# A change to a kernel

A Trainium2 kernel in raw Bass. Each change is traced through the code before it is run; then its result is given, and at the end why.

## The inputs

The reference program's inputs, by name, type and shape:

~~~text
x: float32 [32, 128, 128]
ctx_1024: float32 [32, 77, 128]
L0_attn_Wq: float32 [1024, 128]
L0_attn_Wk: float32 [1024, 128]
L0_attn_Wv: float32 [1024, 128]
L0_attn_Wg: float32 [8, 128]
L0_attn_bg: float32 [8]
L0_attn_Wdl: float32 [96, 128]
L0_attn_Lparam: float32 [8, 12]
L0_attn_Wo: float32 [128, 1024]
L0_attn_ln_g: float32 [128]
L0_attn_ln_b: float32 [128]
L0_xattn_Wq: float32 [128, 128]
L0_xattn_bq: float32 [128]
L0_xattn_Wk: float32 [128, 128]
L0_xattn_bk: float32 [128]
L0_xattn_Wv: float32 [128, 128]
L0_xattn_bv: float32 [128]
L0_xattn_Wo: float32 [128, 128]
L0_xattn_bo: float32 [128]
L0_ffn_norm_weight: float32 [128]
L0_ffn_gate_w: float32 [8, 128]
L0_ffn_w1: float32 [8, 256, 128]
L0_ffn_b1: float32 [8, 256]
L0_ffn_w2: float32 [8, 128, 256]
L0_ffn_b2: float32 [8, 128]
L1_attn_Wqkv: float32 [384, 128]
L1_attn_Wout: float32 [128, 128]
L1_attn_Wpos: float32 [16, 4]
L1_attn_coeffs: float32 [4, 101]
L1_xattn_ln_gamma: float32 [128]
L1_xattn_ln_beta: float32 [128]
L1_xattn_w_q: float32 [128, 1024]
L1_xattn_w_kv: float32 [128, 2048]
L1_xattn_w_out: float32 [1024, 128]
L1_xattn_b_out: float32 [128]
L1_xattn_gate: float32 [1]
L1_ffn_router_w: float32 [16, 128]
L1_ffn_gate_up_proj: float32 [16, 128, 256]
L1_ffn_down_proj: float32 [16, 128, 128]
L1_ffn_shared_gate_w: float32 [512, 128]
L1_ffn_shared_up_w: float32 [512, 128]
L1_ffn_shared_down_w: float32 [128, 512]
~~~

## The kernel

This version passes the check below. Parts that the changes do not touch are left out, as marked.

~~~python
from collections import namedtuple
from contextlib import ExitStack
import numpy as np
import concourse.bass as bass
from concourse import mybir
F32 = mybir.dt.float32
BF16 = mybir.dt.bfloat16
U32 = mybir.dt.uint32
I32 = mybir.dt.int32
ALU = mybir.AluOpType
ACT = mybir.ActivationFunctionType
AX = mybir.AxisListType
P = 128
BATCH = 32
T = 128
D = 128
M = 77
G = 4
# ... lines 19 to 34 left out
        self.engine, self.semaphore, self.i, self.per_group, self.links = engine, semaphore, i, per_group, 0
# ... lines 36 to 44 left out
class Core:
# ... lines 46 to 53 left out
        self.ident = self.sbuf("ident", [P, P])
# ... lines 55 to 57 left out
        self.bank = ctx.enter_context(nc.psum_tensor("bank", [P, 8, 512], F32))
    def sbuf(self, name, shape, dtype=F32):
        return self.ctx.enter_context(self.nc.sbuf_tensor(name, shape, dtype))
# ... lines 61 to 63 left out
    def semaphore(self, name):
# ... lines 65 to 78 left out
    def __init__(self, core, sbuf, name, eps=LN_EPS):
        self.core, self.nc, self.eps = core, core.nc, eps
# ... lines 81 to 110 left out
class Norm(Moments):
# ... lines 112 to 129 left out
    def xnT_by_scalar(self, act, i, bank):
        act.wait_ge(self.flipped, at(i, 1, 1))
        self.nc.scalar.copy(self.xnT[:, :], bank[:, :]).then_inc(self.xnT_ready, 1)
class Weights:
    def __init__(self, core):
        self.core, self.loads, self.landed, self.count = core, [], {}, {}
    def load(self, stage, name, shape, source, dtype=F32):
        if stage not in self.landed:
            self.landed[stage] = self.core.ctx.enter_context(self.core.nc.semaphore(f"{stage}_weights_landed"))
# ... lines 139 to 143 left out
    def start_loads(self, sp, wanted):
        for stage, tile, source in self.loads:
            if wanted(stage):
                sp.dma_start(tile[tuple(slice(None) for _ in tile.shape)], source).then_inc(self.landed[stage], 16)
H1 = 8
LEVELS = 8
TB = P // LEVELS
NB = T // TB
# ... lines 152 to 156 left out
PH = 2 * H1
# ... lines 158 to 173 left out
def level_constants():
    band = np.zeros((LEVELS, TB, 2 * T - TB), np.float32)
    for b in range(TB):
        for c in range(2 * T - TB):
            distance = b - (c - (T - TB))
# ... lines 179 to 182 left out
    own = np.tile(np.eye(TB, dtype=np.float32), (LEVELS, 1))
    return band.reshape(P, 2 * T - TB), upto, own
def decay_constants():
    row = np.arange(ROWS)
    copy, n, h = row // PH, row % PH // H1, row % H1
    of_batch = (n[:, None] == np.arange(2)[None, :]).astype(np.float32)
    of_head = (h[:, None] == np.arange(H1)[None, :]).astype(np.float32)
    sign = np.where(copy < PARTS, -1.0, np.where(row < KEY_ROW, 0.0, 1.0)).astype(np.float32)
    part = copy % 4
    before = np.stack([-(part >= 1).astype(np.float32), -(part >= 2).astype(np.float32)], axis=1)
    return np.concatenate([of_batch, of_head * sign[:, None], before], axis=1)
def stage1_weights(w, a):
    heads = "(h s) d -> s h d"
    w.s1_wq = w.load("s1_fold", "w_s1_q", [P, H1, D], a["s1_wq"].rearrange(heads, s=P))
    w.s1_wk = w.load("s1_fold", "w_s1_k", [P, H1, D], a["s1_wk"].rearrange(heads, s=P))
    w.s1_wv = w.load("s1_fold", "w_s1_v", [P, H1, D], a["s1_wv"].rearrange(heads, s=P))
    w.s1_woT = w.load("s1_fold", "w_s1_oT", [P, H1, D], a["s1_woT"].rearrange(heads, s=P))
# ... lines 200 to 203 left out
    w.band = w.load("s1", "w_band", [P, 2 * T - TB], a["band"])
    w.upto = w.load("s1_first", "w_upto", [P, T], a["upto"])
    w.own = w.load("s1", "w_own", [P, TB], a["own"])
    w.s1_rows = w.load("s1_first", "w_s1_rows", [ROWS, 2 + H1 + 2], a["s1_rows"])
def stage1(nc, core, w, a, scratch, bias_dram, waits, following):
    with ExitStack() as local:
        def sbuf(name, shape, dtype=F32):
            return local.enter_context(nc.sbuf_tensor(name, shape, dtype))
# ... lines 212 to 224 left out
        qk = sbuf("s1_qk", [P, H1, D])
        vo = sbuf("s1_vo", [P, H1, D])
        qT = sbuf("s1_qT", [P, 3, NB, H1, TB])
        v = sbuf("s1_v", [P, 3, H1 * D])
        raw = sbuf("s1_raw", [P, G, 1 + LEVELS, H1])
        pre = sbuf("s1_pre", [P, 1 + LEVELS, G, H1])
        log = sbuf("s1_log", [P, 1 + LEVELS, G, H1])
        rates = sbuf("s1_rates", [P, 2, COPIES, PH])
        soft = sbuf("s1_soft", [P, LEVELS, G, H1])
        lam = sbuf("s1_lam", [P, 2, NB, G, H1])
        level = sbuf("s1_level", [P, 2, NB, H1, TB])
# ... lines 236 to 245 left out
        sem = core.plain_semaphore
        constants_ready = sem("s1_constants_ready")
# ... lines 248 to 253 left out
        parts_ready = sem("s1_parts_ready")
        columns_ready = sem("s1_columns_ready")
        moving_ready = sem("s1_moving_ready")
# ... lines 257 to 263 stand in the diff
        rstd_ready = sem("s1_rstd_ready")
        shift_ready = sem("s1_shift_ready")
        xn_ready = sem("s1_xn_ready")
# ... lines 267 to 271 left out
        soft_ready = sem("s1_soft_ready")
        spilled = sem("s1_spilled")
        lam_landed = sem("s1_lam_landed")
# ... lines 275 to 292 left out
        bank = core.bank
        LEVEL, SCORE, OUT = 2, 4, 6
        waits.update(x_of=lambda engine, g: engine.wait_ge(x_ready, g + 1),
                     memory=lambda engine: engine.wait_ge(out_done, BATCH),
                     score_banks=lambda pe: pe.wait_ge(aT_ready, UNITS1),
# ... lines 298 to 303 stand in the diff
        reversed_bias = (w.s1_wv, w.s1_woT)
        place = {}
        def take(*user):
            place[user] = len(place)
# ... lines 308 to 313 stand in the diff
        def group_at(step, phase):
# ... lines 315 to 320 stand in the diff
                    take("decay", u)
            if 0 <= step + 1 < BATCH:
# ... lines 323 to 325 left out
            if group_at(step, TURN) is not None:
                take("xnT", group_at(step, TURN))
            if group_at(step, SMALLS) is not None:
                take("small", group_at(step, SMALLS))
            if group_at(step, SOFT) is not None:
                take("sums", group_at(step, SOFT))
# ... lines 332 to 339 left out
        def _(sp):
# ... lines 341 to 345 left out
            def rearrange_levels(g):
                sp.wait_ge(soft_ready, g + 1)
                if g:
                    sp.wait_ge(lam_landed, g * 16 * LEVELS)
                sp.dma_start(scratch[:, :, :], soft[:, :, :, :].rearrange("p l n h -> p l (n h)")).then_inc(spilled, 16)
# ... lines 351 to 359 stand in the diff
                sp.wait_ge(bias_spilled, 16)
                for k in range(2):
# ... lines 362 to 366 left out
            w.start_loads(sp, lambda stage: stage == "s1_fold")
# ... lines 368 to 387 left out
        def _(pool):
            def rstd_of(g):
                pool.wait_ge(moments_ready, g + 1)
                nc.gpsimd.tensor_tensor(variance[:, :], moments[:, g % 2, :, 1], core.eps[LN_EPS][:, :],
                                        ALU.add).then_inc(variance_ready, 1)
                pool.wait_ge(variance_ready, g + 1)
                if g >= 2:
                    pool.wait_ge(xn_ready, g - 1)
                nc.gpsimd.tensor_tensor(rstd[:, g % 2, :], variance[:, :], core.minus_half[:, :],
                                        ALU.pow).then_inc(rstd_ready, 1)
            def level_of(b):
                g, n = b // G, b % G
                pool.wait_ge(lam_landed, (g + 1) * 16 * LEVELS)
                if b >= 2:
                    pool.wait_ge(level_done, max(early_of(b - 2), late_of(b - 2)) + 1)
                nc.gpsimd.tensor_tensor(
                    level[:, b % 2, :, :, :],
                    lam[:, g % 2, :, n, :].unsqueeze(3).to_broadcast([P, NB, H1, TB]),
                    w.own[:, :].unsqueeze(1).unsqueeze(1).to_broadcast([P, NB, H1, TB]),
                    ALU.mult).then_inc(level_ready, 1)
            def operands_of(j):
                pool.wait_ge(parts_ready, j // 2 + 1)
                pool.wait_ge(w.landed["s1_first"], w.count["s1_first"])
# ... lines 411 to 413 left out
                shape = [KEY_ROW, NB, H1, TB]
                nc.gpsimd.tensor_tensor(
                    moving[rows, j % 2, :, :].rearrange("p f (a h b) -> p (f a) h b", h=H1, b=TB),
                    parts[rows, j % 2, :].rearrange("p (a b) -> p a b", b=TB).unsqueeze(2).to_broadcast(shape),
# ... lines 418 to 439 left out
            nc.gpsimd.memset(core.ident[:, :], 0.0).then_inc(constants_ready, 1)
            pool.wait_ge(constants_ready, 1)
            nc.gpsimd.affine_select(out=core.ident[:, :], in_=core.ident[:, :], compare_op=ALU.not_equal, fill=1.0, base=0,
# ... lines 443 to 450 stand in the diff
                    operands_of((step - OPERANDS) // 2)
                if group_at(step, G + 1) is not None:
                    rstd2_of(group_at(step, G + 1))
                if group_at(step, G + 2) is not None:
# ... lines 455 to 460 left out
        def _(act):
            def xn_of(g):
                act.wait_ge(shift_ready, g + 1)
                if g >= 3:
                    act.wait_ge(y_ready, G * (g - 2))
                for n in range(G):
                    last = nc.scalar.activation(xn[:, g % 3, n, :], core.x[:, g * G + n, :], ACT.Identity,
                                                bias=shift[:, g % 2, n:n + 1], scale=rstd[:, g % 2, n:n + 1])
                last.then_inc(xn_ready, 1)
# ... lines 470 to 478 left out
            def keep_q(b, c):
# ... lines 480 to 482 left out
                nc.scalar.copy(qT[:, b % 3, :, c * (H1 // 2):(c + 1) * (H1 // 2), :].rearrange("p a h b -> p h a b"),
                               bank[:, ring_bank("q", b, c), :].rearrange("p (h a b) -> p h a b", a=NB,
                                                                          b=TB)).then_inc(drained, 1)
            def keep_v(b, c):
# ... lines 487 to 489 left out
                nc.scalar.copy(v[:, b % 3, c * 512:(c + 1) * 512],
                               bank[:, ring_bank("v", b, c), :]).then_inc(drained, 1)
            def keep_xnT(g):
# ... lines 493 to 495 left out
                nc.scalar.copy(xnT[:, g % 3, :], bank[:, ring_bank("xnT", g), :]).then_inc(drained, 1)
            def keep_small(g):
# ... lines 498 to 500 left out
                nc.scalar.copy(raw[:, :, :, :].rearrange("p n l h -> p (n l h)"),
                               bank[:, ring_bank("small", g), 0:G * SMALL]).then_inc(drained, 1)
            def logs_of(g):
                act.wait_ge(magnitude_ready, g + 1)
                nc.scalar.activation(log[:, :, :, :], log[:, :, :, :], ACT.Exp).then_inc(exp_ready, 1)
                act.wait_ge(exp_ready, g + 1)
                nc.scalar.activation(log[:, :, :, :], log[:, :, :, :], ACT.Ln, bias=1.0).then_inc(log_ready, 1)
            def keep_sums(g):
                act.wait_ge(filled, place["sums", g] + 1)
                if g:
                    act.wait_ge(parts_ready, g)
                nc.scalar.copy(sums[:, :, :].rearrange("p j t -> p (j t)"),
# ... lines 513 to 519 stand in the diff
                nc.scalar.copy(by_head, bank[0:H, ring_bank("by_head", 0), 0:SPAN]).then_inc(drained, 1)
            def keep_bias(k):
# ... lines 522 to 527 stand in the diff
                    for u in units_of(step):
                        decay_of(u)
                    for u in units_of(step):
# ... lines 531 to 536 left out
                if group_at(step, TURN) is not None:
                    keep_xnT(group_at(step, TURN))
                if group_at(step, SMALLS) is not None:
# ... lines 540 to 555 stand in the diff
                    following.by_scalar(act, "keys")
                    following.by_scalar(act, "flip")
                if step == BATCH:
# ... lines 559 to 569 stand in the diff
                dve.wait_ge(x_landed[g % 2], (g // 2 + 1) * 16)
                for n in range(G):
                    last = nc.vector.bn_stats(stats[:, n, :], core.x[:, g * G + n, :])
                last.then_inc(stats_ready, 1)
                dve.wait_ge(stats_ready, g + 1)
                core.hold_vector()
                if g >= 2:
                    dve.wait_ge(shift_ready, g - 1)
                for n in range(G):
                    last = nc.vector.bn_aggr(moments[:, g % 2, n, :], stats[:, n, :])
                last.then_inc(moments_ready, 1)
            def shift_of(g):
                dve.wait_ge(rstd_ready, g + 1)
                if g >= 2:
                    dve.wait_ge(xn_ready, g - 1)
                nc.vector.scalar_tensor_tensor(shift[:, g % 2, :], moments[:, g % 2, :, 0], -1.0,
                                               rstd[:, g % 2, :], ALU.mult, ALU.mult).then_inc(shift_ready, 1)
            def magnitude_of(g):
                dve.wait_ge(drained, place["small", g] + 1)
                if g == 0:
                    dve.wait_ge(w.landed["s1_first"], w.count["s1_first"])
                nc.vector.tensor_tensor(
                    pre[:, :, :, :].rearrange("p l n h -> p n l h"), raw[:, :, :, :],
                    w.s1_bias[:, :].rearrange("p (l h) -> p l h", h=H1).unsqueeze(1).to_broadcast(
                        [P, G, 1 + LEVELS, H1]), ALU.add).then_inc(pre_ready, 1)
                dve.wait_ge(pre_ready, g + 1)
                nc.vector.scalar_tensor_tensor(log[:, :, :, :], pre[:, :, :, :], -1.0, pre[:, :, :, :], ALU.mult,
                                               ALU.min).then_inc(magnitude_ready, 1)
            def soft_of(g):
                dve.wait_ge(log_ready, g + 1)
# ... lines 600 to 605 stand in the diff
                    last = nc.vector.scalar_tensor_tensor(
                        rates[:, j, :, :], pre[:, 0, n, :].rearrange("p n h -> p (n h)").unsqueeze(1).to_broadcast(shape),
# ... lines 608 to 615 stand in the diff
                    rows = slice(0, KEY_ROW)
                    for early, to in ((True, TH), (False, T)):
                        nc.vector.tensor_copy(columns_of(rows, k, early),
                                              of_batch[rows, :].unsqueeze(2).to_broadcast([KEY_ROW, 2, to]))
                    rows = slice(KEY_ROW, ROWS)
                    nc.vector.tensor_copy(
                        moving[rows, k, :, :].rearrange("p f (a h b) -> p (f a) h b", h=H1, b=TB),
                        of_head[rows, :].unsqueeze(1).unsqueeze(3).to_broadcast(
                            [ROWS - KEY_ROW, NB, H1, TB])).then_inc(rows_ready, 1)
# ... lines 625 to 637 left out
            def columns_of_keys(j):
                dve.wait_ge(parts_ready, j // 2 + 1)
                if j >= 2:
                    dve.wait_ge(filled, place["decay", late_of(2 * j - 3)] + 1)
                rows = slice(KEY_ROW, ROWS)
                for early, to in ((True, TH), (False, T)):
                    shape = [ROWS - KEY_ROW, 2, to]
                    last = nc.vector.tensor_tensor(
                        columns_of(rows, j % 2, early), parts[rows, j % 2, 0:to].unsqueeze(1).to_broadcast(shape),
                        of_batch[rows, :].unsqueeze(2).to_broadcast(shape), ALU.mult)
                last.then_inc(columns_ready, 1)
# ... lines 649 to 655 left out
            def product(b, u, into, rows, t):
                return nc.vector.tensor_tensor(
                    aT[into, b % 2, :, t].rearrange("p h (a b) -> p a h b", b=TB),
                    bank[rows, SCORE + u % 2, :].rearrange("p (a h b) -> p a h b", h=H1, b=TB),
                    weight[rows, u % 2, :].rearrange("p (a h b) -> p a h b", h=H1, b=TB), ALU.mult)
# ... lines 661 to 699 left out
            for step in range(FIRST, LAST):
                if group_at(step, G + 2) is not None:
                    z_of(group_at(step, G + 2))
                if 0 <= step < BATCH:
                    for u in units_of(step):
                        weight_of(u)
                if 2 <= step <= BATCH + 1:
# ... lines 707 to 729 stand in the diff
                if step == BATCH - 4:
                    following.by_vector(dve, "norm")
        @block.tensor
        def _(pe):
            def fill(*user):
                if place[user] >= len(RINGED):
                    pe.wait_ge(drained, place[user] - len(RINGED) + 1)
                return ring_bank(*user)
# ... lines 738 to 744 stand in the diff
            def flip_xn(g):
                into = fill("xnT", g)
                if g == 0:
                    pe.wait_ge(constants_ready, 2)
                pe.wait_ge(xn_ready, g + 1)
                for n in range(G):
                    last = nc.tensor.transpose(bank[:, into, n * T:(n + 1) * T], xn[:, g % 3, n, :],
                                               core.ident[:, :])
                last.then_inc(filled, 1)
            def small_of(g):
                into = fill("small", g)
                if g == 0:
                    pe.wait_ge(w.landed["s1_first"], w.count["s1_first"])
# ... lines 758 to 767 left out
                                            rates[:, j, :, :].rearrange("p r c -> p (r c)"), w.upto[:, :],
                                            start=True, stop=True)
                last.then_inc(filled, 1)
# ... lines 771 to 782 stand in the diff
            def logdecay_of(u, into):
                b = batch_of(u)
                j, n = b // 2, b % 2
# ... lines 786 to 797 left out
            def level_part(b, u, a, rows, **position):
                start = T - TB - TB * a
                c = a % (NB // 2)
                return nc.tensor.matmul(
                    bank[rows, LEVEL + u % 2, c * H1 * TB:(c + 1) * H1 * TB],
# ... lines 803 to 843 left out
            def filters():
                into = fill("filtered", 0)
                pe.wait_ge(w.landed["bias"], w.count["bias"])
# ... lines 847 to 853 left out
            def flip_bias(k):
                into = fill("bias", k)
                pe.wait_ge(bias_landed, 32)
                half, first = k // 2, 4 * (k % 2)
# ... lines 858 to 863 stand in the diff
                    for u in units_of(step):
                        level_of(u)
# ... lines 866 to 877 left out
                if group_at(step, TURN) is not None:
                    flip_xn(group_at(step, TURN))
                if group_at(step, SMALLS) is not None:
# ... lines 881 to 891 stand in the diff
                    head_bias()
                if 0 <= step - BIAS < 4:
# ... lines 894 to 906 left out
class Softmax:
    def __init__(self, core, sbuf, name, keys, bias=None, shares=False):
        self.core, self.nc, self.keys, self.bias, self.shares = core, core.nc, keys, bias, shares
# ... lines 910 to 926 left out
    def lower_by_vector(self, dve, i, u):
# ... lines 928 to 935 left out
        if self.bias is None:
# ... lines 937 to 951 left out
    def banks_read(self):
        return self.lowered if self.bias is None else self.biased
# ... lines 954 to 967 left out
    def flip_by_tensor(self, pe, i, u, norm=None):
        nc = self.nc
        pe.wait_ge(self.share_ready if self.shares else self.exp_ready, at(i, U, u + 1))
        for q in (2 * u, 2 * u + 1):
            pe.wait_ge(self.pT_ready, at(i, QUADS, max(q - 1, 0)))
            if norm is not None and q == 2 * NORM_FLIP:
                pe.wait_ge(norm.xnT_ready, at(i + 1, 1, 1))
            for j in range(4):
                last = nc.tensor.transpose(self.core.bank[0:self.keys, FLIP + q % 2, j * T:(j + 1) * T],
                                           self.p[:, u % 2, 4 * (q % 2) + j, :], self.core.ident[:, :])
# ... lines 978 to 1003 left out
def narrow_attention(nc, core, w, s, t, before, stack, ctxT_dram=None, bias=None):
# ... lines 1005 to 1008 left out
    def sbuf(name, shape, dtype=F32):
        return stack.enter_context(nc.sbuf_tensor(s + name, shape, dtype))
# ... lines 1011 to 1027 left out
    def x_at(b, count=1):
# ... lines 1029 to 1034 left out
    sem = core.plain_semaphore
# ... lines 1036 to 1062 left out
    bank = core.bank
# ... lines 1064 to 1073 left out
    for step in range(BATCH + 1):
# ... lines 1075 to 1102 left out
    def by_gpsimd(pool, piece, following=None):
        def rstd_of(g):
            pool.wait_ge(moments_ready, g + 1)
            if g and not cross:
                pool.wait_ge(xn_ready, G * g)
            nc.gpsimd.tensor_scalar(minus_mean[:, :], moments[:, :, 0], -1.0, 0.0, ALU.mult,
                                    ALU.add).then_inc(minus_mean_ready, 1)
            nc.gpsimd.tensor_tensor(variance[:, :], moments[:, :, 1], core.eps[LN_EPS][:, :],
                                    ALU.add).then_inc(variance_ready, 1)
            pool.wait_ge(variance_ready, g + 1)
            nc.gpsimd.tensor_tensor(rstd[:, :], variance[:, :], core.minus_half[:, :],
                                    ALU.pow).then_inc(rstd_ready, 1)
            pool.wait_ge(minus_mean_ready, g + 1)
            pool.wait_ge(rstd_ready, g + 1)
            nc.gpsimd.tensor_tensor(shift[:, :], minus_mean[:, :], rstd[:, :], ALU.mult).then_inc(shift_ready, 1)
# ... lines 1118 to 1137 left out
        if piece == "norm":
            pool.wait_ge(w.landed[s], w.count[s])
# ... lines 1140 to 1180 left out
    def by_scalar(act, piece, following=None):
        def xn_of(g, batches=range(G)):
            act.wait_ge(shift_ready, g + 1)
            if g:
                act.wait_ge(filled, place["xn", g - 1] + 1)
            for n in batches:
                nc.scalar.activation(xn[:, n, :], x_at(g * G + n)[:, 0, :], ACT.Identity,
                                     bias=shift[:, n:n + 1],
                                     scale=rstd[:, n:n + 1]).then_inc(xn_ready, 1)
        def keep_xnT(g):
            act.wait_ge(filled, place["xn", g] + 1)
            nc.scalar.copy(xnT[:, :], bank[:, flip_bank("xn", g), :]).then_inc(drained, 1)
        def keep_k(g):
# ... lines 1194 to 1199 left out
            else:
                nc.scalar.copy(out, into).then_inc(drained, 1)
# ... lines 1202 to 1234 left out
        def keep_bias():
            act.wait_ge(filled, place["bias", 0] + 1)
            nc.scalar.copy(bo[:, :], bank[:, flip_bank("bias", 0), 0:D]).then_inc(drained, 1)
# ... lines 1238 to 1240 left out
        if piece == "keys":
            act.wait_ge(w.landed[s], w.count[s])
# ... lines 1243 to 1254 left out
        for step in range(BATCH + 1):
# ... lines 1256 to 1283 left out
    def by_vector(dve, piece, following=None):
        def moments_of(g):
            before.x_of(dve, g)
            for n in range(G):
                last = nc.vector.bn_stats(stats[:, n, :], x_at(g * G + n)[:, 0, :])
            last.then_inc(stats_ready, 1)
            dve.wait_ge(stats_ready, g + 1)
            core.hold_vector()
            for n in range(G):
                last = nc.vector.bn_aggr(moments[:, n, :], stats[:, n, :])
            last.then_inc(moments_ready, 1)
# ... lines 1295 to 1342 left out
        if piece == "norm":
            moments_of(0)
            if cross:
                dve.wait_ge(w.landed[s], w.count[s])
# ... lines 1347 to 1355 left out
        for step in range(BATCH + 3):
# ... lines 1357 to 1380 left out
    def by_tensor(pe, piece, following=None):
# ... lines 1382 to 1456 left out
        if piece == "keys":
            pe.wait_ge(w.landed[s], w.count[s])
# ... lines 1459 to 1474 left out
        for step in range(BATCH + 3):
# ... lines 1476 to 1505 left out
    def main(following=None):
        nonlocal p, peak, pT, v, ones, inverse, oT
        with ExitStack() as local:
            def late(name, shape):
                return local.enter_context(nc.sbuf_tensor(s + name, shape, F32))
# ... lines 1511 to 1519 left out
            def _(sp):
# ... lines 1521 to 1526 left out
            def _(pool):
                by_gpsimd(pool, "main", following)
            @core.block.scalar
            def _(act):
                by_scalar(act, "main", following)
            @core.block.vector
            def _(dve):
                by_vector(dve, "main", following)
            @core.block.tensor
            def _(pe):
                by_tensor(pe, "main", following)
    after = After(x_of=lambda engine, g: engine.wait_ge(x_ready, G * (g + 1)),
                  memory=lambda engine: engine.wait_ge(x_ready, BATCH), score_banks=None, work_bank=None,
                  gather=None, turns=Turns(place, filled, drained, flip_bank, wait_turn))
# ... lines 1541 to 1590 left out
def stage3(nc, core, w, a, sorted_dram, done_dram, regions_cleared, before, stack):
    def sbuf(name, shape, dtype=F32):
        return stack.enter_context(nc.sbuf_tensor("s3_" + name, shape, dtype))
# ... lines 1594 to 1620 left out
    earlier = sbuf("earlier", [P, P], BF16)
# ... lines 1622 to 1634 left out
    def sem(name):
        return core.ctx.enter_context(nc.semaphore("s3_" + name))
# ... lines 1637 to 1643 left out
    constants_ready = sem("constants_ready")
# ... lines 1645 to 1671 left out
    bank = core.bank
# ... lines 1673 to 1735 left out
    def clear_rows(sp, region, k, done):
        count = (region.stop - region.start) // CLEARINGS3
        piece = sorted_dram[region.start + k * count:region.start + (k + 1) * count, :]
        sp.dma_start(piece.rearrange("(p j) d -> p (j d)", p=P).rearrange("p (r c) -> p r c", c=GT),
                     zero[:, :].unsqueeze(1).to_broadcast([P, count * D // P // GT, GT])).then_inc(done, 16)
# ... lines 1741 to 1764 left out
    def by_gpsimd(pool, piece, following=None):
# ... lines 1766 to 1799 left out
        if piece == 0:
            nc.gpsimd.memset(zero[:, :], 0.0).then_inc(zero_ready, 1)
            pool.wait_ge(w.landed["s6"], w.count["s6"])
# ... lines 1803 to 1805 left out
            nc.gpsimd.tensor_copy(earlier[:, :], w.earlier[:, :]).then_inc(constants_ready, 1)
# ... lines 1807 to 1819 left out
        for step, g in sent_at(18).items():
# ... lines 1821 to 1880 left out
        if step in (1, 2):
            add_part(dve, g, step - 1, 0, G)
    def by_scalar(act, piece, following=None):
# ... lines 1884 to 1923 left out
        def keep_combineT(g):
            act.wait_ge(filled_of("ahead or combine", g), place_of("ahead or combine", g) + 1)
            nc.scalar.copy(combineT[:, :], bank[0:E3, turn_bank("ahead or combine", g), :]).then_inc(drained, 1)
# ... lines 1927 to 1932 left out
        def keep_counts():
            act.wait_ge(filled, turn["counts", 0] + 1)
            nc.scalar.copy(counts[:, :], bank[:, turn_bank("counts", 0), 0:E3]).then_inc(drained, 1)
# ... lines 1936 to 1955 left out
        def keep_hidden(q):
            u = FIRST + q
            hidden_free(u)
            for c in range(CHUNKS):
                act.wait_ge(filled, turn["hidden", q, c] + 1)
                nc.scalar.copy(hT[:, u % 2, c, :], bank[:, turn_bank("hidden", q, c), :]).then_inc(drained, 1)
        if piece in range(BATCH + 1):
# ... lines 1963 to 1971 left out
            if piece in TOKENS_AT:
                act.wait_ge(w.landed["s3"], w.count["s3"])
# ... lines 1974 to 2021 left out
    def by_vector(dve, piece, following=None):
        def moments_of(g):
            before.x_of(dve, g)
            if g:
                dve.wait_ge(moments_ready, g)
            for n in range(G):
                last = nc.vector.bn_stats(stats[:, n, :], core.x[:, g * G + n, :])
            last.then_inc(stats_ready, 1)
            dve.wait_ge(stats_ready, g + 1)
            core.hold_vector()
            for n in range(G):
                last = nc.vector.bn_aggr(moments[:, g, n, :], stats[:, n, :])
            last.then_inc(moments_ready, 1)
        def route(g):
# ... lines 2036 to 2056 left out
            if g >= DENSE:
# ... lines 2058 to 2061 left out
                if j == 0:
                    dve.wait_ge(constants_ready, 1)
# ... lines 2064 to 2166 left out
        if piece in range(BATCH + 3):
            if piece % G == 3 and piece > G:
                moments_of(piece // G - 1)
            if piece in CHOSEN_AT:
                g = CHOSEN_AT[piece]
                if g == DENSE:
                    dve.wait_ge(w.landed["s3"], w.count["s3"])
                    dve.wait_ge(w.landed["s6"], w.count["s6"])
# ... lines 2175 to 2181 left out
        dve.wait_ge(w.landed["s3"], w.count["s3"])
        dve.wait_ge(w.landed["s6"], w.count["s6"])
# ... lines 2184 to 2215 left out
    def by_tensor(pe, piece, following=None):
# ... lines 2217 to 2328 left out
        if piece in range(BATCH + 1):
            for name, g in ROUTED_AT[piece]:
                pe.wait_ge(w.landed["s3"], w.count["s3"])
# ... lines 2332 to 2341 left out
        pe.wait_ge(w.landed["s3"], w.count["s3"])
# ... lines 2343 to 2393 left out
    def main(following):
        nonlocal b1_all, b2_all, h, padded, ends, starts, gaps, passed, skipped, owner, owners, owners_index, pairs, pairs_index
        nonlocal place, done
        with ExitStack() as local:
            def late(name, shape, dtype=F32):
                return local.enter_context(nc.sbuf_tensor("s3_" + name, shape, dtype))
# ... lines 2400 to 2416 left out
            def _(sp):
                by_sync(sp)
            @core.block.gpsimd
            def _(pool):
                by_gpsimd(pool, "main", following)
            @core.block.scalar
            def _(act):
                by_scalar(act, "main", following)
            @core.block.vector
            def _(dve):
                by_vector(dve, "main", following)
            @core.block.tensor
            def _(pe):
# ... lines 2430 to 2438 left out
    after = After(x_of=x_of, memory=lambda engine: engine.wait_ge(core.set_back, 1),
                  score_banks=lambda pe: pe.wait_ge(hT_ready, CHUNKS * UNITS3),
                  work_bank=lambda pe: pe.wait_ge(out_used, LAST), gather=gather,
                  spent=lambda pool: pool.wait_ge(out_used, FIRST + QUADS3), results=late_results)
# ... lines 2443 to 2449 left out
    before = row[None, :] - np.arange(TAPS)[:, None]
# ... lines 2451 to 2501 left out
def stage5(nc, core, w, ctxT_dram, route, x_from):
    with ExitStack() as local:
        def sbuf(name, shape, dtype=F32):
            return local.enter_context(nc.sbuf_tensor(name, shape, dtype))
# ... lines 2506 to 2513 left out
        vo = w.bias
# ... lines 2515 to 2525 left out
        sem = core.plain_semaphore
# ... lines 2527 to 2551 left out
        bank = core.bank
# ... lines 2553 to 2559 left out
        for step in range(BATCH + 1):
# ... lines 2561 to 2576 left out
        FOLDS = 4
# ... lines 2578 to 2582 left out
        def _(sp):
# ... lines 2584 to 2592 left out
        def _(pool):
            x_from(pool)
            pool.wait_ge(w.landed["s5"], w.count["s5"])
            pool.wait_ge(w.landed["s6"], w.count["s6"])
            nc.gpsimd.memset(ctx[:, :, :, 0:LEFT], 0.0)
            nc.gpsimd.memset(ctx[:, :, :, LEFT + M:WIDE], 0.0).then_inc(cleared, 1)
            def rstd_of(g, which):
                k = 2 * g + which
                pool.wait_ge(moments_ready, k + 1)
                nc.gpsimd.tensor_tensor(variance[:, :], moments[:, which, :, 1], core.eps[LN_EPS][:, :],
                                        ALU.add).then_inc(variance_ready, 1)
                pool.wait_ge(variance_ready, k + 1)
                nc.gpsimd.tensor_tensor(rstd[:, which, :], variance[:, :], core.minus_half[:, :],
                                        ALU.pow).then_inc(rstd_ready, 1)
# ... lines 2607 to 2637 left out
        def _(act):
            x_from(act)
            act.wait_ge(w.landed["s5"], w.count["s5"])
            act.wait_ge(w.landed["s6"], w.count["s6"])
# ... lines 2642 to 2647 left out
            def keep_key(g, h):
# ... lines 2649 to 2651 left out
                nc.scalar.copy(kT[:, g % 2, h, :], bank[:, ring_bank("k", g, h), 0:GM]).then_inc(drained, 1)
# ... lines 2653 to 2671 left out
            for k in range(FOLDS):
                act.wait_ge(keys_folded, k + 1)
                nc.scalar.activation(folded(kq, k), fold_bank(k), ACT.Copy, scale=float(DH5) ** -0.5).then_inc(kq_ready, 1)
# ... lines 2675 to 2697 left out
        def _(dve):
            x_from(dve)
            dve.wait_ge(w.landed["s5"], w.count["s5"])
            dve.wait_ge(w.landed["s6"], w.count["s6"])
            def moments_of(g, which, source):
                k = 2 * g + which
                for n in range(G):
                    last = nc.vector.bn_stats(stats[:, n, :], source(n))
                last.then_inc(stats_ready, 1)
                dve.wait_ge(stats_ready, k + 1)
                core.hold_vector()
                for n in range(G):
                    last = nc.vector.bn_aggr(moments[:, which, n, :], stats[:, n, :])
                last.then_inc(moments_ready, 1)
            def xn_of(g):
                dve.wait_ge(rstd_ready, 2 * g + 1)
                for n in range(G):
                    nc.vector.tensor_scalar(xn[:, n, :], core.x[:, g * G + n, :], moments[:, 0, n, 0:1],
                                            rstd[:, 0, n:n + 1], ALU.subtract, ALU.mult).then_inc(xn_ready, 1)
                dve.wait_ge(xn_ready, G * (g + 1))
                moments_of(g, 1, lambda n: xn[:, n, :])
# ... lines 2719 to 2762 left out
            for k in range(FOLDS):
# ... lines 2764 to 2766 left out
                nc.vector.tensor_copy(folded(vo, k), fold_bank(FOLDS + k)).then_inc(vo_ready, 1)
# ... lines 2768 to 2787 left out
        def _(pe):
            x_from(pe)
            pe.wait_ge(w.landed["s5"], w.count["s5"])
            pe.wait_ge(w.landed["s6"], w.count["s6"])
            def fold(k, left, right, folded):
                for pair in range(H // 4):
                    for e in range(2):
                        c, rows = H // 4 * k + pair, slice(DH5 * e, DH5 * (e + 1))
                        last = nc.tensor.matmul(fold_bank(2 * k + e)[:, pair, :], left[rows, c % PAIRS, :],
                                                right[rows, c % PAIRS, :], start=True, stop=True,
                                                tile_position=(DH5 * e, 0))
                        if pair == H // 4 - 1:
                            last.then_inc(folded, 1)
# ... lines 2801 to 2826 left out
            def scores_of(b):
                g, n = b // G, b % G
                pe.wait_ge(drained, max(place["xn", g], place["k", g, H - 1]) + 1)
                if b == 0:
                    pe.wait_ge(vo_ready, FOLDS)
# ... lines 2832 to 2862 left out
            pe.wait_ge(kq_ready, FOLDS)
# ... lines 2864 to 2901 left out
    w.earlier = w.load("s6", "w_earlier", [P, P], a["earlier"])
# ... lines 2903 to 2905 left out
class Routing:
    def __init__(self, core, w, stack, sorted_dram, regions_cleared):
        self.core, self.nc, self.w, self.sorted_dram = core, core.nc, w, sorted_dram
        self.regions_cleared = regions_cleared
        def sbuf(name, shape, dtype=F32):
            return stack.enter_context(core.nc.sbuf_tensor("s6_" + name, shape, dtype))
        def sem(name):
            return core.plain_semaphore("s6_" + name)
# ... lines 2914 to 2928 left out
        self.earlier = sbuf("earlier", [P, P], BF16)
        self.before = sbuf("before", [P, BATCH, E6])
# ... lines 2931 to 2934 left out
        self.constants_ready = sem("constants_ready")
# ... lines 2936 to 2973 left out
    def constants_by_gpsimd(self):
# ... lines 2975 to 2977 left out
        self.nc.gpsimd.tensor_copy(self.earlier[:, :], self.w.earlier[:, :]).then_inc(self.constants_ready, 1)
    def by_vector(self, dve, step):
        nc, w = self.nc, self.w
        for g, k in self.phases(step):
# ... lines 2982 to 3001 left out
            if k == 4:
# ... lines 3003 to 3024 left out
                if g == 0:
                    dve.wait_ge(self.constants_ready, 1)
# ... lines 3027 to 3073 left out
    def by_scalar(self, act, step):
        nc, bank, ring = self.nc, self.core.bank, self.ring
        for g, k in self.phases(step):
            if k == 2:
                act.wait_ge(ring.filled, ring.place["xnT", g] + 1)
                nc.scalar.copy(self.xnT(g), bank[:, ring.bank("xnT", g), :]).then_inc(ring.drained, 1)
# ... lines 3080 to 3096 left out
        nc, bank, ring = self.nc, self.core.bank, self.ring
# ... lines 3098 to 3127 left out
def stage6(nc, core, w, route, out, sorted_dram, done_dram, x_from):
    with ExitStack() as local:
        def sbuf(name, shape, dtype=F32):
            return local.enter_context(nc.sbuf_tensor(name, shape, dtype))
# ... lines 3132 to 3152 left out
        sem = core.plain_semaphore
# ... lines 3154 to 3167 left out
        bank, ring = core.bank, route.ring
# ... lines 3169 to 3182 left out
        for step in range(BATCH + 2, LAST):
# ... lines 3184 to 3199 left out
        def _(sp):
# ... lines 3201 to 3224 left out
        def _(pool):
# ... lines 3226 to 3239 left out
        def _(act):
# ... lines 3241 to 3247 left out
            def keep_rows(q):
# ... lines 3249 to 3251 left out
                nc.scalar.copy(rowsT[:, q % 2, :], bank[:, ring.bank("rows", q), :]).then_inc(ring.drained, 1)
# ... lines 3253 to 3259 left out
            def keep_hidden(q):
# ... lines 3261 to 3263 left out
                nc.scalar.copy(hiddenT[:, q % 2, :], bank[:, ring.bank("hidden", q), :]).then_inc(ring.drained, 1)
# ... lines 3265 to 3290 left out
        def _(dve):
# ... lines 3292 to 3395 left out
        def _(pe):
# ... lines 3397 to 3522 left out
def program(nc, a, out):
    scratch = nc.dram_tensor("lam_scratch", [P, LEVELS, G * H1], F32, kind="Internal").ap()
# ... lines 3525 to 3527 left out
    with ExitStack() as ctx:
        core = Core(nc, ctx)
# ... lines 3530 to 3538 left out
        with nc.Block() as block:
# ... lines 3540 to 3544 left out
            stage1(nc, core, w, a, scratch, bias_dram, waits, second)
# ... lines 3546 to 3560 left out
            def _(sp):
                for stage in w.landed:
                    sp.wait_ge(w.landed[stage], w.count[stage])
# ... lines 3564 to 3573 left out
~~~

## The check

Each version is built for the chip and then run in the instruction-level simulator with its race detector on. The run must end, and the outputs must be finite and agree with the reference within bounds. A version can fail by a data race, a semaphore race, a deadlock, NaN or inf, wrong values, a read of memory that it has not written, or a refusal by the build. The simulator fills memory that was never written with NaN and refuses most reads of bytes that still belong to an earlier tile.

## Change 1, to the kernel above

~~~diff
--- before.py
+++ after.py
@@ -257,7 +257,8 @@
         bias_spilled = sem("s1_bias_spilled")
         bias_landed = sem("s1_bias_landed")
         fold_done = sem("s1_fold_done")
-        fold_kept = sem("s1_fold_kept")
+        qk_kept = sem("s1_qk_kept")
+        vo_kept = sem("s1_vo_kept")
         stats_ready = sem("s1_stats_ready")
         moments_ready = sem("s1_moments_ready")
         variance_ready = sem("s1_variance_ready")
@@ -298,6 +299,7 @@
                      work_bank=lambda pe: pe.wait_ge(y_ready, BATCH))
         FIRST, LAST = -2 * G, BATCH + 3
         FOLD, FOLDS = 2, 5
+        WARMING = 40
         FILTERED, BY_HEAD, BIAS = 10, 11, 22
         filtered = w.s1_wq[0:FILTERS, 0:2, :].rearrange("p k d -> p (k d)")[:, 0:SPAN]
         by_head = w.s1_wk[0:H, 0:2, :].rearrange("p k d -> p (k d)")[:, 0:SPAN]
@@ -308,6 +310,10 @@
         def ring_bank(*user):
             return RINGED[place[user] % len(RINGED)]
         of_batch, of_head = w.s1_rows[:, 0:2], w.s1_rows[:, 2:2 + H1]
+        def lam_rows(g, l):
+            return lam[l * TB:(l + 1) * TB, g % 2, :, :, :].rearrange("b a n h -> b a (n h)")
+        def scratch_rows(l):
+            return scratch[:, l, :].rearrange("(a b) c -> b a c", b=TB)
         def columns_of(rows, k, early):
             columns = stationary[rows, k, 0:2 * TH] if early else stationary[rows, k, 2 * TH:]
             return columns.rearrange("p (n t) -> p n t", n=2)
@@ -315,6 +321,10 @@
             g, rest = divmod(step - phase, G)
             return g if rest == 0 and 0 <= g < GROUPS else None
         NORM, SCALE, TURN, SMALLS, MAGNITUDE, SOFT, OPERANDS = -8, -7, -6, -5, -4, -3, -2
+        def normed_at(step):
+            return 1 if step == TURN else group_at(step, NORM) if step != NORM + G else None
+        def scaled_at(step):
+            return 1 if step == MAGNITUDE else group_at(step, SCALE) if step != SCALE + G else None
         for step in range(FIRST, LAST):
             if 0 <= step < BATCH:
                 for u in units_of(step):
@@ -351,9 +361,8 @@
                 sp.wait_ge(spilled, (g + 1) * 16)
                 if g >= 2:
                     sp.wait_ge(level_ready, G * (g - 1))
-                for l in range(LEVELS):
-                    sp.dma_start(lam[l * TB:(l + 1) * TB, g % 2, :, :, :].rearrange("b a n h -> b a (n h)"),
-                                 scratch[:, l, :].rearrange("(a b) c -> b a c", b=TB)).then_inc(lam_landed, 16)
+                for l in range(LEVELS if g else LEVELS // 2):
+                    sp.dma_start(lam_rows(g, l), scratch_rows(l)).then_inc(lam_landed, 16)
             def spread_bias():
                 sp.wait_ge(drained, place["by_head", 0] + 1)
                 sp.dma_start(bias_dram[:, :], by_head).then_inc(bias_spilled, 16)
@@ -443,8 +452,8 @@
                                     pattern=[[-1, P]], channel_multiplier=1).then_inc(constants_ready, 1)
             nc.gpsimd.memset(aT[:, :, :, 0:TH], 0.0).then_inc(corner_cleared, 1)
             for step in range(FIRST, LAST):
-                if group_at(step, NORM) is not None:
-                    rstd_of(group_at(step, NORM))
+                if normed_at(step) is not None:
+                    rstd_of(normed_at(step))
                 if 0 <= step + 1 < BATCH:
                     level_of(step + 1)
                 if step % 2 == 0 and 0 <= step - OPERANDS < BATCH:
@@ -513,7 +522,7 @@
                                bank[0:ROWS, ring_bank("sums", g), 0:2 * T]).then_inc(drained, 1)
             def keep_filtered():
                 act.wait_ge(filled, place["filtered", 0] + 1)
-                act.wait_ge(fold_kept, H1)
+                act.wait_ge(fold_done, H1)
                 nc.scalar.copy(filtered, bank[0:FILTERS, ring_bank("filtered", 0), 0:SPAN]).then_inc(drained, 1)
             def keep_by_head():
                 act.wait_ge(filled, place["by_head", 0] + 1)
@@ -522,6 +531,13 @@
                 act.wait_ge(filled, place["bias", k] + 1)
                 nc.scalar.copy(w.bias[:, 4 * k:4 * k + 4, :].rearrange("p h t -> p (h t)"),
                                bank[:, ring_bank("bias", k), :]).then_inc(drained, 1)
+            def keep_vo(h):
+                act.wait_ge(fold_done, h + 1)
+                nc.scalar.copy(vo[:, h, :], bank[:, FOLD + h % FOLDS, D:2 * D]).then_inc(vo_kept, 1)
+            def load_last_levels():
+                act.wait_ge(spilled, 16)
+                for l in range(LEVELS // 2, LEVELS):
+                    nc.scalar.dma_start(lam_rows(0, l), scratch_rows(l)).then_inc(lam_landed, 16)
             nc.scalar.preload_act_table_set("natural_log_exp_and_others")
             for step in range(FIRST, LAST):
                 if 0 <= step < BATCH:
@@ -540,16 +556,22 @@
                     keep_small(group_at(step, SMALLS))
                 if group_at(step, SOFT) is not None:
                     keep_sums(group_at(step, SOFT))
+                if step == SOFT:
+                    for h in range(FOLDS):
+                        keep_vo(h)
+                    load_last_levels()
+                    for h in range(FOLDS, H1):
+                        keep_vo(h)
                 if step == FILTERED:
                     keep_filtered()
                 if step == BY_HEAD:
                     keep_by_head()
                 if 0 <= step - BIAS < 4:
                     keep_bias(step - BIAS)
-                if group_at(step, SCALE) is not None:
-                    xn_of(group_at(step, SCALE))
                 if group_at(step, MAGNITUDE) is not None:
                     logs_of(group_at(step, MAGNITUDE))
+                if scaled_at(step) is not None:
+                    xn_of(scaled_at(step))
                 if step == BATCH - 3:
                     following.by_scalar(act, "norm")
                 if step == BATCH - 1:
@@ -559,11 +581,10 @@
                     following.by_scalar(act, "queries")
         @block.vector
         def _(dve):
-            def fold_keep(h):
+            def keep_qk(h):
                 dve.wait_ge(fold_done, h + 1)
-                into = FOLD + h % FOLDS
-                nc.vector.tensor_scalar(qk[:, h, :], bank[:, into, 0:D], float(D) ** -0.5, None, ALU.mult)
-                nc.vector.tensor_copy(vo[:, h, :], bank[:, into, D:2 * D]).then_inc(fold_kept, 1)
+                nc.vector.tensor_scalar(qk[:, h, :], bank[:, FOLD + h % FOLDS, 0:D], float(D) ** -0.5, None,
+                                        ALU.mult).then_inc(qk_kept, 1)
             def moments_of(g):
                 if g == 0:
                     dve.wait_ge(constants_ready, 2)
@@ -600,6 +621,8 @@
                 if g:
                     dve.wait_ge(filled, place["sums", g - 1] + 1)
                     dve.wait_ge(spilled, g * 16)
+                nc.vector.scalar_tensor_tensor(soft[:, :, :, :], pre[:, 1:, :, :], 0.0, log[:, 1:, :, :], ALU.max,
+                                               ALU.add).then_inc(soft_ready, 1)
                 shape = [P, COPIES, PH]
                 for j in range(2):
                     n = slice(2 * j, 2 * j + 2)
@@ -608,8 +631,6 @@
                         0.0, log[:, 0, n, :].rearrange("p n h -> p (n h)").unsqueeze(1).to_broadcast(shape),
                         ALU.max, ALU.add)
                 last.then_inc(rates_ready, 1)
-                nc.vector.scalar_tensor_tensor(soft[:, :, :, :], pre[:, 1:, :, :], 0.0, log[:, 1:, :, :], ALU.max,
-                                               ALU.add).then_inc(soft_ready, 1)
             def constant_rows():
                 dve.wait_ge(w.landed["s1_first"], w.count["s1_first"])
                 for k in range(2):
@@ -707,23 +728,29 @@
                     y_of(step - 2)
                 if group_at(step, G + 1) is not None:
                     moments2_of(group_at(step, G + 1))
-                if group_at(step, NORM) is not None:
-                    moments_of(group_at(step, NORM))
-                if group_at(step, SCALE) is not None:
+                if normed_at(step) is not None:
+                    moments_of(normed_at(step))
+                if group_at(step, SCALE) is not None and step != SCALE + G:
                     shift_of(group_at(step, SCALE))
-                if step == SCALE:
+                if step == TURN:
                     constant_rows()
+                    shift_of(1)
+                if step == OPERANDS:
+                    for h in range(4):
+                        keep_qk(h)
                 if group_at(step, OPERANDS) is not None:
                     parts_of(group_at(step, OPERANDS))
-                if step % 2 == 0 and 0 <= step - OPERANDS < BATCH:
+                if step % 2 == 0 and 0 < step - OPERANDS < BATCH:
                     columns_of_keys((step - OPERANDS) // 2)
                 if group_at(step, MAGNITUDE) is not None:
                     magnitude_of(group_at(step, MAGNITUDE))
                 if group_at(step, SOFT) is not None:
                     soft_of(group_at(step, SOFT))
-                if step == SOFT:
-                    for h in range(H1):
-                        fold_keep(h)
+                if step == OPERANDS:
+                    for h in range(4, H1):
+                        keep_qk(h)
+                if step == OPERANDS:
+                    columns_of_keys(0)
                 if 0 <= step < BATCH:
                     for u in units_of(step):
                         aT_of(u)
@@ -738,7 +765,8 @@
             def fold(h):
                 into = FOLD + h % FOLDS
                 if h >= FOLDS:
-                    pe.wait_ge(fold_kept, h - FOLDS + 1)
+                    pe.wait_ge(qk_kept, h - FOLDS + 1)
+                    pe.wait_ge(vo_kept, h - FOLDS + 1)
                 nc.tensor.matmul(bank[:, into, 0:D], w.s1_wq[:, h, :], w.s1_wk[:, h, :], start=True, stop=True)
                 nc.tensor.matmul(bank[:, into, D:2 * D], w.s1_wv[:, h, :], w.s1_woT[:, h, :], start=True,
                                  stop=True).then_inc(fold_done, 1)
@@ -771,12 +799,16 @@
             def query_of(b, c):
                 into = fill("q", b, c)
                 pe.wait_ge(drained, place["xnT", b // G] + 1)
+                if b == 0:
+                    pe.wait_ge(qk_kept, 4 * (c + 1))
                 for k in range(H1 // 2):
                     last = nc.tensor.matmul(bank[:, into, k * T:(k + 1) * T], qk[:, c * (H1 // 2) + k, :],
                                             xnT[:, b // G % 3, b % G * T:(b % G + 1) * T], start=True, stop=True)
                 last.then_inc(filled, 1)
             def value_of(b, c):
                 into = fill("v", b, c)
+                if b == 0:
+                    pe.wait_ge(vo_kept, 4 * (c + 1))
                 nc.tensor.matmul(bank[:, into, :], xnT[:, b // G % 3, b % G * T:(b % G + 1) * T],
                                  vo[:, c * (H1 // 2):(c + 1) * (H1 // 2), :].rearrange("p h d -> p (h d)"),
                                  start=True, stop=True).then_inc(filled, 1)
@@ -858,6 +890,9 @@
                 nc.tensor.matmul(bank[:, into, :], w.flip[:, :],
                                  reversed_bias[half][:, first:first + 4, :].rearrange("p h t -> p (h t)"), start=True,
                                  stop=True).then_inc(filled, 1)
+            pe.wait_ge(constants_ready, 2)
+            for _ in range(WARMING):
+                nc.tensor.transpose(bank[:, FOLD, 0:P], core.ident[:, :], core.ident[:, :])
             for step in range(FIRST, LAST):
                 if 0 <= step < BATCH:
                     logdecays_of(step)
@@ -881,11 +916,15 @@
                     small_of(group_at(step, SMALLS))
                 if group_at(step, SOFT) is not None:
                     sums_of(group_at(step, SOFT))
+                if step == MAGNITUDE:
+                    pe.wait_ge(w.landed["s1_fold"], w.count["s1_fold"])
+                    for h in range(2):
+                        fold(h)
                 if step == SOFT:
-                    pe.wait_ge(w.landed["s1_fold"], w.count["s1_fold"])
-                    for h in range(H1):
+                    for h in range(2, H1):
                         fold(h)
-                    pe.wait_ge(fold_kept, H1)
+                    pe.wait_ge(qk_kept, H1)
+                    pe.wait_ge(vo_kept, H1)
                 if step == FILTERED:
                     filters()
                 if step == BY_HEAD:
~~~

### Trace

1. The diff in order.
 - `fold_kept` is split into `qk_kept` and `vo_kept`. `WARMING = 40` is new.
 - `lam_rows` and `scratch_rows` name the old lam DMA operands.
 - `normed_at` and `scaled_at` move group 1's norm from step -4 to -6, and its scaling from -3 to -4.
 - SP loads only four lam levels for g = 0, and ACT loads the other four.
 - `keep_filtered` waits on `fold_done`.
 - `keep_vo` is on ACT and `keep_qk` on DVE, over banks 2 to 6.
 - `xn_of` follows `logs_of`. `soft` is issued before `rates`.
 - `constant_rows` moves to -6. `columns_of_keys(0)` moves to the end of step -2's preparation.
 - PE gets warming transposes in bank 2, an earlier `fold(0..1)`, and waits in `query_of` and `value_of`.

2. Group schedule. `normed_at(-8)` is 0, `normed_at(-6)` is 1, `normed_at(-4)` is None and `normed_at(0)` is 2. `scaled_at(-7)` is 0, `scaled_at(-4)` is 1, `scaled_at(-3)` is None and `scaled_at(1)` is 2. Each group occurs once and in order. DVE's separate shift condition skips -3 and runs `shift_of(1)` at -6. The last groups keep their old steps.

3. Does the early group 1 overwrite `stats` or `variance` in use? DVE runs moments 0 (-8), shift 0 (-7, waits `rstd_ready` 1), then moments 1 (-6). `rstd_ready` 1 follows Pool's pow, which read variance 0, and that follows `moments_ready` 1. The old stats and variance readers are therefore finished. `shift_of(1)` waits `rstd_ready` 2. Pool reaches `rstd_of(1)` at -6 needing only `moments_ready` 2, which DVE has already issued. Moments 2 at step 0 follows `shift_of(1)`, whose wait covers the group 1 aggregation. Slots g % 2 for shift and rstd are 1, unused before.

4. ACT at -4 runs `logs_of(0)` and then `xn_of(1)`, which waits `shift_ready` 2. DVE issued that shift at -6, before `magnitude_of(0)`. PE's `flip_xn(1)` at -2 waits `xn_ready` 2. Neither direction closes a cycle. The SP lines that load x are left out, so their pacing cannot be checked.

5. Warming. PE waits `constants_ready` 2, which is the affine_select's increment, so `ident` is complete. Forty fp32 transposes write bank 2, columns 0:128. The next bank 2 writer is `fold(0)` on PE with `start=True`. The Trainium skill's PSUM page states that PE matmuls complete in program order, and `fold_done` 1 therefore follows the warming too. Nobody reads warming output.

6. Fold progress. PE at -4 waits for the weights and runs folds 0 and 1 into banks 2 and 3. At -3, after `sums_of(0)`, folds 2, 3 and 4 go into banks 4, 5 and 6, giving `fold_done` 5. Fold 5 needs `qk_kept` 1 and `vo_kept` 1. Can DVE reach `keep_qk(0)`? At -3 it runs `soft_of(0)`, waiting `log_ready` 1 from ACT at -4. At -2 it runs `keep_qk(0..3)` before `parts_of(0)`, waiting `fold_done` 1 to 4, already available. ACT at -3 runs `keep_sums(0)`, filled by PE before the folds, and then `keep_vo(0..4)` needing `fold_done` 5. Folds 5, 6 and 7 thus need counts 1, 2 and 3, all reachable.

7. The rest of the fold. `parts_of(0)` follows the sums drained by ACT at -3. Its printed part is incomplete, but its producer is ahead of the blocking ACT load. DVE then keeps 4 to 7 as `fold_done` reaches 8, and `qk_kept` is 8. ACT's `keep_vo(5..7)` follows `load_last_levels`, whose `spilled >= 16` comes from SP after `soft_ready` 1. That DVE soft instruction is issued at -3 and depends on no later PE fold. `vo_kept` reaches 8, and PE passes both waits without a cycle.

8. Operands and slot reuse in the fold. ACT reads fp32 PSUM columns 128:256 and writes `vo` in SBUF, which is legal. DVE reads columns 0:128 and writes `qk`. Reuse of bank 2 by fold 5 waits for both first readers, and likewise banks 3 and 4 for folds 6 and 7. A final wait for both counts at 8 comes before later PE use. `query_of(0, c)` and `value_of(0, c)` wait for 4 and 8, matching heads 0:4 and 4:8, and `value_of` reads the ACT-written `vo`.

9. One question stays: may ACT and DVE read the same bank together? `keep_vo(h)` and `keep_qk(h)` both wait only `fold_done >= h + 1`. For h = 5, `keep_vo(5)` follows the DMA issues and `keep_qk(5)` follows `parts_of(0)`; no semaphore orders the two. The Trainium skill's PSUM page says even two reads of one bank and quadrant collide on silicon. The columns are disjoint and both accesses are reads, so no bytes race, and values cannot differ by ordering in a byte-level model. Whether the detector counts a read against a read is not shown. This is a real exposure.

10. lam counts. For g = 0 SP issues l = 0..3 and ACT l = 4..7: 8 × 16 = 128 in total, on partitions 0:64 and 64:128. `level_of(0)` waits 128, the full sum, so partial completions from two queues cannot satisfy it. SP's `rearrange_levels(1)` waits 128 before rewriting scratch, so ACT's reads are over. ACT's `spilled >= 16` can be met only by the g = 0 spill. For g = 1 SP sends all eight, reaching 256. For g = 7 the target is 1024, as before.

11. Soft before rates. Both WAR waits, on the g - 1 sums and on `spilled`, precede both writes. `soft_ready` sits on soft and `rates_ready` on the last rates instruction. The later `magnitude_of` overwrites `pre` and `log` after `parts_of`, which follows the sums made from `rates_ready`, so the earlier soft is finished too.

12. `keep_filtered` overwrites `s1_wq` rows. Its readers are the fold matmuls, and `fold_done` 8 is their completion; qk and vo readers never touch that tile. `keep_by_head` follows it on ACT and overwrites `s1_wk`, with the same readers.

13. `columns_of_keys`: `0 < step - OPERANDS` drops j = 0 at -2, and the new call supplies it once; j = 1 remains at step 0. `constant_rows` at -6 still precedes the consumers. Its readers wait `rows_ready` or follow operands at -2.

14. Weighing: no count falls short, no cycle appears, and each byte has a writer ahead of its reader. The riskiest new access is the ACT and DVE read pair on one fold bank. Its data is closed by `fold_done` and its reuse by the two kept waits; only a read-read bank check could refuse it. The forecast leans to a pass, with that conflict as the main alternative.

Verdict before the run: it passes the check (chance of passing: 70 in 100).

### Result

The version failed with a data race.

~~~text
PsumBankConflict: PSUM bank conflict (core 0): Activation READ(bank) and the earlier DVE READ(bank) both use PSUM bank 2, partitions 0-31, and nothing orders them: the earlier instruction is DVE instruction #32 and engine Activation is only synchronized with DVE instructions through #31.
Prior Instruction I-1375 : DVE TensorScalarPtr wait:S[s1_fold_done]>=1 out=[dt.float32@s1_qk_set:[[1024, 128], [1, 128]]] in=[dt.float32@bank_set+1024:[[4096, 128], [1, 128]], 0.08838834764831845] op0=AluOpType.mult reverse0=False op1=AluOpType.bypass reverse1=False apply_transpose=False is_tensor_scalar_addr=False is_scalar_tensor_tensor=False is_tensor_tensor_scan=False negate_second_output=False  update:S[s1_qk_kept]++1
Current Instruction I-547 : ACT TensorCopy wait:S[s1_fold_done]>=1 out=[dt.float32@s1_vo_set:[[1024, 128], [1, 128]]] in=[dt.float32@bank_set+1152:[[4096, 128], [1, 128]]]  update:S[s1_vo_kept]++1
~~~

## Why change 1 failed

Another version passed the same check. Against the failing version (the hunks that bear on the fault; 8 others are left out):

~~~diff
--- before.py
+++ after.py
@@ -298,7 +298,7 @@
                      score_banks=lambda pe: pe.wait_ge(aT_ready, UNITS1),
                      work_bank=lambda pe: pe.wait_ge(y_ready, BATCH))
         FIRST, LAST = -2 * G, BATCH + 3
-        FOLD, FOLDS = 2, 5
+        FOLD, FOLDS, WARM = 2, 4, 6
         WARMING = 40
         FILTERED, BY_HEAD, BIAS = 10, 11, 22
         filtered = w.s1_wq[0:FILTERS, 0:2, :].rearrange("p k d -> p (k d)")[:, 0:SPAN]
@@ -531,9 +531,10 @@
                 act.wait_ge(filled, place["bias", k] + 1)
                 nc.scalar.copy(w.bias[:, 4 * k:4 * k + 4, :].rearrange("p h t -> p (h t)"),
                                bank[:, ring_bank("bias", k), :]).then_inc(drained, 1)
-            def keep_vo(h):
-                act.wait_ge(fold_done, h + 1)
-                nc.scalar.copy(vo[:, h, :], bank[:, FOLD + h % FOLDS, D:2 * D]).then_inc(vo_kept, 1)
+            def keep_vo(c):
+                act.wait_ge(fold_done, 2 * c + 2)
+                nc.scalar.copy(vo[:, 4 * c:4 * c + 4, :].rearrange("p h d -> p (h d)"),
+                               bank[:, FOLD + 2 * c + 1, :]).then_inc(vo_kept, 1)
             def load_last_levels():
                 act.wait_ge(spilled, 16)
                 for l in range(LEVELS // 2, LEVELS):
@@ -581,9 +580,10 @@
                     following.by_scalar(act, "queries")
         @block.vector
         def _(dve):
-            def keep_qk(h):
-                dve.wait_ge(fold_done, h + 1)
-                nc.vector.tensor_scalar(qk[:, h, :], bank[:, FOLD + h % FOLDS, 0:D], float(D) ** -0.5, None,
+            def keep_qk(c):
+                dve.wait_ge(fold_done, 2 * c + 1)
+                nc.vector.tensor_scalar(qk[:, 4 * c:4 * c + 4, :].rearrange("p h d -> p (h d)"),
+                                        bank[:, FOLD + 2 * c, :], float(D) ** -0.5, None,
                                         ALU.mult).then_inc(qk_kept, 1)
             def moments_of(g):
                 if g == 0:
@@ -762,14 +760,13 @@
                 if place[user] >= len(RINGED):
                     pe.wait_ge(drained, place[user] - len(RINGED) + 1)
                 return ring_bank(*user)
-            def fold(h):
-                into = FOLD + h % FOLDS
-                if h >= FOLDS:
-                    pe.wait_ge(qk_kept, h - FOLDS + 1)
-                    pe.wait_ge(vo_kept, h - FOLDS + 1)
-                nc.tensor.matmul(bank[:, into, 0:D], w.s1_wq[:, h, :], w.s1_wk[:, h, :], start=True, stop=True)
-                nc.tensor.matmul(bank[:, into, D:2 * D], w.s1_wv[:, h, :], w.s1_woT[:, h, :], start=True,
-                                 stop=True).then_inc(fold_done, 1)
+            def fold(k):
+                left, right = (w.s1_wv, w.s1_woT) if k % 2 else (w.s1_wq, w.s1_wk)
+                for j in range(4):
+                    h = k // 2 * 4 + j
+                    last = nc.tensor.matmul(bank[:, FOLD + k, j * D:(j + 1) * D], left[:, h, :], right[:, h, :],
+                                            start=True, stop=True)
+                last.then_inc(fold_done, 1)
             def flip_xn(g):
                 into = fill("xnT", g)
                 if g == 0:
~~~

The change split the readers of each fold bank. `keep_qk(h)` on DVE reads columns `0:D` of bank `FOLD + h % FOLDS`, and `keep_vo(h)` on ACT reads columns `D:2 * D` of the same bank. Both wait only for `fold_done >= h + 1`. The message names I-1375 and I-547, both with wait `s1_fold_done>=1`, so h = 0. Offsets 1024 and 1152 are columns 0 and 128 of bank 2 (512 floats per bank). ACT was synchronized with DVE only through #31, and the read is #32.

The rule comes from the message and from the Trainium skill's PSUM page: two engines' accesses to one bank and quadrant must be ordered, reads against reads and disjoint columns included. In the passing kernel `fold_keep` did both reads on DVE, so the rule on two engines did not apply to them.

The repair makes `fold(k)` write the four qk heads of a half into bank `FOLD + k` for even k, and the vo heads into the next bank for odd k. DVE then reads banks 2 and 4, ACT banks 3 and 5. This removes the shared bank, so it is a cure. The index `FOLD + k` also gives each of the four folds its own bank, which ends the reuse of fold banks.

A chip could be harmed. The skill page measured ScalarE and VectorE reads colliding, with status 1004 and mostly wrong data, when they overlap. Whether these two overlap in time on a chip was not run.

The trace in hindsight. Step 9 reached the pair: "no semaphore orders the two", and cited the page on read against read. It then set this aside with "no bytes race" and "Whether the detector counts a read against a read is not shown". That assumed a byte-level check, although the page makes bank and quadrant the unit. The check's list names a data race but no bank conflict, and the result shows that a PSUM bank conflict counts as one. Step 14 left the closure to `fold_done`, which orders both reads after the matmul and not against each other.

Step 9 also argued from h = 5, the second use of bank 2. The first meeting is h = 0: `keep_vo(0)` and `keep_qk(0)` with `fold_done` at 1, and nothing between ACT and DVE after that. Step 8 checked the columns and the reuse waits, which protect PE's next write and order no reader against the other.

Step 13 stated that the readers of the constant rows "wait `rows_ready` or follow operands"; no printed line shows a wait on `rows_ready`, so that closure was unsupported.

To carry over. When a change splits the draining of one PSUM bank and quadrant between ScalarE and VectorE, look for what orders the two engines' accesses against each other, directly or through another engine. A shared wait on the matmul does not order them, and disjoint columns or read-only access do not excuse the missing order.
